# A change to a kernel

A Trainium2 kernel in raw Bass. Each change is traced through the code before it is run; then its result is given, and at the end why.

## The inputs

From the reference program:

~~~python
kernel_name = 'mk_flamingo_gated_d2_seqx_r4_1937d4'
~~~

The reference program's inputs, by name, type and shape:

~~~text
x: float32 [16, 256, 256]
ctx_1024: float32 [16, 77, 256]
mask_1x1xSxS2_fk0: float32 [1, 1, 256, 77]
mask_BxS2_bf0: bool [16, 77]
g_xattn: float32 [2]
g_ffn: float32 [2]
L0_xattn_Wq: float32 [256, 256]
L0_xattn_bq: float32 [256]
L0_xattn_Wk: float32 [256, 256]
L0_xattn_bk: float32 [256]
L0_xattn_Wv: float32 [256, 256]
L0_xattn_bv: float32 [256]
L0_xattn_Wp: float32 [256, 256]
L0_xattn_bp: float32 [256]
L0_ffn_gate_w: float32 [8, 256]
L0_ffn_w1: float32 [8, 256, 256]
L0_ffn_b1: float32 [8, 256]
L0_ffn_w2: float32 [8, 256, 256]
L0_ffn_b2: float32 [8, 256]
L0_ffn_w3: float32 [8, 256, 256]
L0_ffn_b3: float32 [8, 256]
L0_ffn_sw1: float32 [256, 256]
L0_ffn_sb1: float32 [256]
L0_ffn_sw2: float32 [256, 256]
L0_ffn_sb2: float32 [256]
L0_ffn_sw3: float32 [256, 256]
L0_ffn_sb3: float32 [256]
L1_xattn_Wq: float32 [256, 256]
L1_xattn_bq: float32 [256]
L1_xattn_Wk: float32 [256, 256]
L1_xattn_bk: float32 [256]
L1_xattn_Wv: float32 [256, 256]
L1_xattn_bv: float32 [256]
L1_xattn_Wo: float32 [256, 256]
L1_xattn_bo: float32 [256]
L1_xattn_ln1_g: float32 [256]
L1_xattn_ln1_b: float32 [256]
L1_xattn_W1: float32 [256, 1024]
L1_xattn_b1: float32 [1024]
L1_xattn_W2: float32 [1024, 256]
L1_xattn_b2: float32 [256]
L1_xattn_ln2_g: float32 [256]
L1_xattn_ln2_b: float32 [256]
L1_ffn_ln1_g: float32 [256]
L1_ffn_ln1_b: float32 [256]
L1_ffn_w1: float32 [1024, 256]
L1_ffn_b1: float32 [1024]
L1_ffn_ln2_g: float32 [1024]
L1_ffn_ln2_b: float32 [1024]
L1_ffn_w2: float32 [256, 1024]
L1_ffn_b2: float32 [256]
~~~

## The kernel

This version passes the check below. Parts that the changes do not touch are left out, as marked.

~~~python
import numpy as np
from contextlib import ExitStack
import concourse.bass as bass
from concourse import mybir
from concourse.alu_op_type import AluOpType as ALU
F32 = mybir.dt.float32
F32R = mybir.dt.float32r
U8 = mybir.dt.uint8
U32 = mybir.dt.uint32
I32 = mybir.dt.int32
ACT = mybir.ActivationFunctionType
AX = mybir.AxisListType
P = 128
BATCH, SEQ, DIM = 16, 256, 256
CTX = 77
CTXP = CTX + 1
HEADS, HD = 16, 16
# ... lines 18 to 21 left out
HPC = P // HD
VW = HD + 2
UNITS = KC * BT
PAIRS = HPC * CTXP
PC = -(-PAIRS // P)
# ... lines 27 to 58 left out
def heads_of(chunk):
    if chunk == 0:
        return 0, HPC
    first = chunk * P // CTXP
    return first, (min((chunk + 1) * P, PAIRS) - 1) // CTXP - first + 1
def column_of(chunk):
    return sum(heads_of(c)[1] for c in range(chunk)) * VW
def value_pieces():
    for h in range(HPC):
        pair, end = h * CTXP, (h + 1) * CTXP
        while pair < end:
            stop = min(end, (pair // P + 1) * P)
            yield h, pair - h * CTXP, stop - pair, pair // P, pair % P
            pair = stop
PIECES = len(list(value_pieces()))
def after(engine, semaphore, value):
    if not (isinstance(value, int) and value <= 0):
        engine.wait_ge(semaphore, value)
# ... lines 77 to 79 left out
        self.count = n + base
# ... lines 81 to 84 left out
def paired_blocks(engine, count, body, base=0, reach=1):
# ... lines 86 to 91 left out
def lay_out(i):
# ... lines 93 to 98 left out
    ctx = np.zeros((BATCH, P, KC, CTXP), np.float32)
# ... lines 100 to 134 left out
def flamingo_kernel(nc, d, out):
# ... lines 136 to 140 left out
    with root:
        def sb(scope, name, shape, dt=F32):
            return scope.enter_context(nc.sbuf_tensor("s_" + name, shape, dt))
        def sem(name):
            return root.enter_context(nc.semaphore(name))
        x = sb(root, "x", [P, TILES, DIM])
        ident = sb(root, "ident", [P, P])
        ones_r = sb(root, "ones_r", [P, P], F32R)
        ones = sb(root, "ones", [P, P])
        headmask = sb(root, "headmask", [P, HPC])
# ... lines 151 to 157 left out
        PSUM = root.enter_context(nc.psum_tensor("PSUM", [P, 8, 512], F32))
# ... lines 159 to 167 left out
        class AttentionSignals:
# ... lines 169 to 186 left out
            ln_rstd = sem("a_ln_rstd")
            ln_done = sem("a_ln_done")
            ln_kept = sem("a_ln_kept")
            xt_ps = sem("a_xt_ps")
            x_round = sem("a_x_round")
            x_split = sem("a_x_split")
            q_ps = sem("a_q_ps")
            q_round = sem("a_q_round")
            q_split = sem("a_q_split")
            kv_ps = sem("a_kv_ps")
            kv_done = sem("a_kv_done")
            k_rounded = sem("a_k_rounded")
            k_residue = sem("a_k_residue")
            kd_done = sem("a_kd_done")
            scores_ps = sem("a_scores_ps")
            max_done = sem("a_max_done")
            scores_read = sem("a_scores_read")
            exp_done = sem("a_exp_done")
            pt_ps = sem("a_pt_ps")
            pt_done = sem("a_pt_done")
            pv_ps = sem("a_pv_ps")
            sum_done = sem("a_sum_done")
            o_done = sem("a_o_done")
            ot_ps = sem("a_ot_ps")
            o_round = sem("a_o_round")
            o_split = sem("a_o_split")
            y_ps = sem("a_y_ps")
            y_done = sem("a_y_done")
            mixed = sem("a_mixed")
            slot_copied = sem("a_slot_copied")
            mask_cast = sem("a_mask_cast")
        class Attention(AttentionSignals):
            def __init__(self, stage, scope, sums=None, w_raw=None):
                self.stage = stage
                self.base = BATCH * stage
                n = f"a{stage}_"
                two = range(2)
                self.w_raw = w_raw if stage else sb(scope, n + "w_raw", [P, 4, MATRIX])
                self.w_hi = sb(scope, n + "w_hi", [P, 4, KC, DIM], F32R)
                self.w_lo = sb(scope, n + "w_lo", [P, 4, KC, DIM], F32R)
                self.bv = sb(scope, n + "bv", [CTXP, DIM])
                self.bias = sb(scope, n + "bias", [P, DIM])
                self.bias_parts = sb(scope, n + "bias_parts", [P, DIM], F32R)
                self.bq, self.bk = COL_BQ[stage], COL_BK[stage]
                self.mv = sb(scope, n + "mv", [P, BT, 2])
                self.stats = sb(scope, n + "stats", [P, BT, 6])
                self.var_eps = sb(scope, n + "var_eps", [P, BT])
                self.rstd = sb(scope, n + "rstd", [P, BT])
                self.xn = sb(scope, n + "xn", [P, BT, DIM])
                self.x_hi = sb(scope, n + "x_hi", [P, KC, SEQ], F32R)
                self.x_lo = sb(scope, n + "x_lo", [P, KC, SEQ], F32R)
                self.q_hi = [sb(scope, n + f"q_hi{z}", [P, KC, SEQ], F32R) for z in two]
                self.q_lo = [sb(scope, n + f"q_lo{z}", [P, KC, SEQ], F32R) for z in two]
                self.ctx = [sb(scope, n + f"ctx{z}", [P, KC, CTXP]) for z in two]
                self.ctx_hi = [sb(scope, n + f"ctx_hi{z}", [P, KC, CTXP], F32R) for z in two]
                self.ctx_lo = [sb(scope, n + f"ctx_lo{z}", [P, KC, CTXP], F32R) for z in two]
                self.k = sb(scope, n + "k", [P, KC, CTXP])
                self.k_round = sb(scope, n + "k_round", [P, KC, CTXP], F32R)
                self.k_rest = sb(scope, n + "k_rest", [P, KC, CTXP])
                self.kd_hi = [sb(scope, n + f"kd_hi{z}", [P, KC, HPC, CTXP], F32R) for z in two]
                self.kd_lo = [sb(scope, n + f"kd_lo{z}", [P, KC, HPC, CTXP], F32R) for z in two]
                self.v = [sb(scope, n + f"v{z}", [CTXP, HEADS, VW]) for z in two]
                self.v_diagonal = [sb(scope, n + f"v_diagonal{z}", [P, KC, column_of(PC)]) for z in two]
                self.pairs = [sb(scope, n + f"prob{z}", [P, PC, P]) for z in two]
                self.prob = [t[:].rearrange("p c n -> p (c n)")[:, 0:PAIRS].rearrange("p (h n) -> p h n", n=CTXP) for t in self.pairs]
                self.row_max = [sb(scope, n + f"row_max{z}", [P, HPC]) for z in two]
                self.prob_t = [sb(scope, n + f"prob_t{z}", [P, PC, P]) for z in two]
                self.row_sum = [sb(scope, n + f"row_sum{z}", [P, HPC, 1]) for z in two]
                self.o = [sb(scope, n + f"o{z}", [P, BT, DIM]) for z in two]
                self.o_hi = sb(scope, n + "o_hi", [P, KC, SEQ], F32R)
                self.o_lo = sb(scope, n + "o_lo", [P, KC, SEQ], F32R)
                if stage == 0:
                    self.mask_raw = sb(scope, n + "mask_raw", [P, BT, CTXP])
                    self.mask = sb(scope, n + "mask", [P, BT, CTXP], F32R)
                    self.ident = sb(scope, n + "ident", [P, P], F32R)
                else:
                    self.slot = [sb(scope, n + f"slot{z}", [P, BT, 2], U32) for z in two]
                    self.rows = sb(scope, n + "rows", [P, BT, 2, DIM])
                    self.mask_u8 = sb(scope, n + "mask_u8", [P, BATCH, CTX], U8)
                    late_sums = sums[:, TILES // 2:, :].rearrange("p t c -> p (t c)")
# ... lines 267 to 274 stand in the diff
            return x[:, bass.ds(BT * b.n, BT), :]
        def split_bias(dve, bias, parts, split, count):
            dve.tensor_tensor(bias[:], bias[:], parts[:].bitcast(F32), ALU.subtract).then_inc(split, 1)
            dve.wait_ge(split, count + 1)
            dve.tensor_scalar(bias[:], bias[:], ident[:, 1:2], None, ALU.mult).then_inc(split, 1)
            dve.wait_ge(split, count + 2)
            dve.scalar_tensor_tensor(parts[:], parts[:].bitcast(F32), ident[:, 0:1], bias[:], ALU.mult, ALU.add).then_inc(split, 1)
        def attention_on_vector(dve, a, z_kept, additive_mask, next_stats=None, next_norm=None):
            def weight_residues():
                for n, i in enumerate(WA_ORDER):
                    dve.wait_ge(a.w_round, 4 * a.stage + n + 1)
                    dve.tensor_tensor(a.w_lo[:, i].rearrange("p k n -> p (k n)"), a.w_raw[:, i],
                                      a.w_hi[:, i].bitcast(F32).rearrange("p k n -> p (k n)"),
                                      ALU.subtract).then_inc(a.w_split, 1)
            def mix(b, s):
                if s == 0:
                    dve.wait_ge(a.rows_in[b.z], 16 * 2 * BT * (b.half + 1))
                else:
                    dve.wait_ge(a.mixed, 2 * b.n + 1)
                for t in range(BT):
                    xt = x[:, bass.ds(BT * b.n + t, 1), :].rearrange("p o c -> p (o c)")
                    last = dve.scalar_tensor_tensor(xt, a.rows[:, t, s, :],
                                                    weight[:, bass.ds(BT * b.n + t, 1), s:s + 1].rearrange("p o c -> p (o c)"),
                                                    xt, ALU.mult, ALU.add)
                last.then_inc(a.mixed, 1)
                if s == 1:
                    dve.wait_ge(a.mixed, 2 * b.n + 2)
            def ln_stats(b):
                if a.stage == 0:
                    dve.wait_ge(a.x_in[b.z], 16 * (b.half + 1))
                for t in range(BT):
                    last = dve.bn_stats(a.stats[:, t, :], x[:, bass.ds(BT * b.n + t, 1), :])
                last.then_inc(a.bn_done, 1)
            def ln_aggregate(b):
                if isinstance(b.n, int):
                    dve.wait_ge(a.bn_done, b.count + 1)
                for t in range(BT):
                    last = dve.bn_aggr(a.mv[:, t, :], a.stats[:, t, :])
                last.then_inc(a.ln_stats, 1)
            def ln_apply(b):
                dve.wait_ge(a.ln_rstd, b.count + 1)
                after(dve, a.xt_ps, b.count)
                if a.stage == 1:
                    after(dve, a.ln_kept, b.n)
                for t in range(BT):
                    last = dve.tensor_scalar(a.xn[:, t, :], x[:, bass.ds(BT * b.n + t, 1), :].rearrange("p o c -> p (o c)"),
                                             a.mv[:, t, 0:1], a.rstd[:, t:t + 1], ALU.subtract, ALU.mult)
                last.then_inc(a.ln_done, 1)
            def x_residue(b):
                dve.wait_ge(a.x_round, b.count + 1)
                dve.tensor_tensor(a.x_lo[:].rearrange("p k n -> p (k n)"), a.misc,
                                  a.x_hi[:].bitcast(F32).rearrange("p k n -> p (k n)"),
                                  ALU.subtract).then_inc(a.x_split, 1)
            def q_residue(b):
                dve.wait_ge(a.q_round, b.count + 1)
                for m in range(KC):
                    last = dve.scalar_tensor_tensor(a.q_lo[b.z][:, m, :], a.misc[:, m * SEQ:(m + 1) * SEQ],
                                                    cols[:, a.bq + m:a.bq + m + 1],
                                                    a.q_hi[b.z][:, m, :].bitcast(F32), ALU.add, ALU.subtract)
                last.then_inc(a.q_split, 1)
            def keys_values(b):
                dve.wait_ge(a.kv_ps, b.count + 1)
                after(dve, a.kd_done, b.count)
                after(dve, a.v_spread[b.z], 16 * PIECES * (b.half + a.base // 2))
                dve.tensor_tensor(a.k[:], a.misc[:, 0:KC * CTXP].rearrange("p (k n) -> p k n", k=KC),
                                  cols[:, a.bk:a.bk + KC].unsqueeze(2).broadcast_to([P, KC, CTXP]), ALU.add)
                dve.tensor_tensor(a.v[b.z][:, :, 0:HD],
                                  a.misc[0:CTXP, DIM:2 * DIM].rearrange("p (h n) -> p h n", n=HD),
                                  a.bv[:].rearrange("p (h n) -> p h n", n=HD),
                                  ALU.add).then_inc(a.kv_done, 1)
            def scores_and_max(j):
                return (a.scores[:, j % 2, :, 0:HPC // 2 * CTXP].rearrange("p c (h n) -> p c h n", n=CTXP),
                        a.row_max[j % 2][:].rearrange("p (c h) -> p c h", c=2))
            def score_max(b, j):
                s, mx = scores_and_max(j)
                dve.wait_ge(a.scores_ps, UNITS * b.count + j + 1)
                dve.tensor_reduce(mx, s, AX.X, ALU.max).then_inc(a.max_done, 1)
            def less_max(b, j):
                u = UNITS * b.count + j
                s, mx = scores_and_max(j)
                dve.wait_ge(a.max_done, u + 1)
                after(dve, a.pt_ps, u - 1)
                dve.tensor_tensor(a.prob[j % 2].rearrange("p (c h) n -> p c h n", c=2), s,
                                  mx.unsqueeze(3).broadcast_to([P, 2, HPC // 2, CTXP]),
                                  ALU.subtract).then_inc(a.scores_read, 1)
            def normalise(b, j):
# ... lines 361 to 363 left out
                dve.reciprocal(a.row_sum[j % 2][:], a.o_ps[:, :, HD:HD + 1]).then_inc(a.sum_done, 1)
                dve.wait_ge(a.sum_done, u + 1)
                dve.tensor_tensor(a.o[b.z][:, qt, m * P:(m + 1) * P].rearrange("p (h n) -> p h n", n=HD),
                                  a.o_ps[:, :, 0:HD], a.row_sum[j % 2][:].broadcast_to([P, HPC, HD]),
                                  ALU.mult).then_inc(a.o_done, 1)
            def o_residue(b):
                dve.wait_ge(a.o_round, b.count + 1)
                dve.tensor_tensor(a.o_lo[:].rearrange("p k n -> p (k n)"), a.o_t_bank,
                                  a.o_hi[:].bitcast(F32).rearrange("p k n -> p (k n)"),
                                  ALU.subtract).then_inc(a.o_split, 1)
# ... lines 374 to 395 left out
                additive_mask()
                for s in range(2):
                    mix(first, s)
                ln_stats(first)
                ln_aggregate(first)
                ln_apply(first)
            keys_values(first)
            x_residue(first)
            q_residue(first)
            if a.stage == 1:
                for s in range(2):
                    mix(second, s)
            ln_stats(second)
            ln_aggregate(second)
            dve.wait_ge(a.bias_round, a.stage + 1)
            split_bias(dve, a.bias, a.bias_parts, a.bias_split, 3 * a.stage)
            def body(b, behind, ahead):
                mixing = ahead > 1 and a.stage == 1
                score_max(b, 0)
                less_max(b, 0)
                if behind:
                    normalise(b.last(), 2)
                if ahead:
                    ln_apply(b.next())
                    keys_values(b.next())
                score_max(b, 1)
                less_max(b, 1)
                if behind:
                    normalise(b.last(), 3)
                if ahead:
                    x_residue(b.next())
                score_max(b, 2)
                normalise(b, 0)
                less_max(b, 2)
                if mixing:
                    mix(b.next().next(), 0)
                elif ahead > 1:
                    ln_stats(b.next().next())
                if behind:
                    o_residue(b.last())
                if mixing:
                    mix(b.next().next(), 1)
                if ahead:
                    q_residue(b.next())
                score_max(b, 3)
                less_max(b, 3)
                normalise(b, 1)
                if mixing:
                    ln_stats(b.next().next())
                    dve.wait_ge(a.bn_done, b.count + 3)
                if behind:
                    residual(b.last())
                if ahead > 1:
                    ln_aggregate(b.next().next())
            paired_blocks(dve, BATCH, body, a.base, 3)
            final = Block(BATCH - 1, 1, (BATCH - 2) // 2, a.base)
            normalise(final, 2)
            if next_stats:
                next_stats()
            normalise(final, 3)
            o_residue(final)
            if next_norm:
                next_norm()
            residual(final)
        def attention_on_scalar(act, a):
            def x_rounded(b):
                act.wait_ge(a.xt_ps, b.count + 1)
                after(act, a.q_ps, b.count)
                act.activation(a.x_hi[:].rearrange("p k n -> p (k n)"), a.misc, ACT.Copy).then_inc(a.x_round, 1)
            def q_rounded(b):
                act.wait_ge(a.q_ps, b.count + 1)
                for m in range(KC):
                    last = act.activation(a.q_hi[b.z][:, m, :], a.misc[:, m * SEQ:(m + 1) * SEQ], ACT.Identity,
                                          bias=cols[:, a.bq + m:a.bq + m + 1])
                last.then_inc(a.q_round, 1)
            def exponential(b, j):
                act.wait_ge(a.scores_read, UNITS * b.count + j + 1)
                act.activation(a.prob[j % 2], a.prob[j % 2], ACT.Exp,
                               scale=HD ** -0.5).then_inc(a.exp_done, 1)
            def transposed(b, j):
# ... lines 476 to 482 stand in the diff
            act.wait_ge(consts_done, 1)
            x_rounded(Block(0, 0, 0, a.base))
            q_rounded(Block(0, 0, 0, a.base))
            def body(b, behind, ahead):
                if behind:
                    transposed(b.last(), 3)
                exponential(b, 0)
                transposed(b, 0)
                exponential(b, 1)
                if ahead:
                    x_rounded(b.next())
                transposed(b, 1)
                if behind:
                    o_rounded(b.last())
                exponential(b, 2)
                if ahead:
                    q_rounded(b.next())
                exponential(b, 3)
                transposed(b, 2)
            paired_blocks(act, BATCH, body, a.base)
            final = Block(BATCH - 1, 1, (BATCH - 2) // 2, a.base)
            transposed(final, 3)
            o_rounded(final)
        def product(pe, ps, pairs, start=True, stop=True):
            n = len(pairs)
            for i, (lh, ll, rh, rl) in enumerate(pairs):
                pe.matmul(ps, lh, rh, start=start and i == 0, stop=False, skip_group_check=not start)
                pe.matmul(ps, ll, rh, start=False, stop=False, skip_group_check=not start)
                last = pe.matmul(ps, lh, rl, start=False, stop=stop and i == n - 1, skip_group_check=not start)
            return last
        def attention_on_tensor(pe, a):
            WQ, WK, WV, WP = range(4)
            def keys_values(b):
                pe.wait_ge(a.ctx_split, b.count + 1)
                after(pe, a.y_done, b.count - 1)
                for m in range(KC):
                    product(pe, a.misc[:, m * CTXP:(m + 1) * CTXP],
                            [(a.w_hi[:, WK, k, m * P:(m + 1) * P], a.w_lo[:, WK, k, m * P:(m + 1) * P],
                              a.ctx_hi[b.z][:, k, :], a.ctx_lo[b.z][:, k, :]) for k in range(KC)])
                product(pe, a.misc[0:CTXP, DIM:2 * DIM],
                        [(a.ctx_hi[b.z][:, k, :], a.ctx_lo[b.z][:, k, :], a.w_hi[:, WV, k, :], a.w_lo[:, WV, k, :])
                         for k in range(KC)]).then_inc(a.kv_ps, 1)
            def transpose_x(b):
                pe.wait_ge(a.ln_done, b.count + 1)
                pe.wait_ge(a.kv_done, b.count + 1)
                for k in range(KC):
                    for t in range(BT):
                        last = pe.transpose(a.misc[:, k * SEQ + t * P:k * SEQ + (t + 1) * P],
                                            a.xn[:, t, k * P:(k + 1) * P], ident[:])
                last.then_inc(a.xt_ps, 1)
            def queries(b):
                pe.wait_ge(a.x_split, b.count + 1)
                for m in range(KC):
                    last = product(pe, a.misc[:, m * SEQ:(m + 1) * SEQ],
                                   [(a.w_hi[:, WQ, k, m * P:(m + 1) * P], a.w_lo[:, WQ, k, m * P:(m + 1) * P],
                                     a.x_hi[:, k, :], a.x_lo[:, k, :]) for k in range(KC)])
                last.then_inc(a.q_ps, 1)
            def score(b, j):
                u = UNITS * b.count + j
                m, qt = j // BT, j % BT
# ... lines 543 to 548 stand in the diff
                    heads = slice(c * HPC // 2, (c + 1) * HPC // 2)
                    ps = a.scores[:, j % 2, c, 0:HPC // 2 * CTXP].rearrange("p (h n) -> p h n", n=CTXP)
                    product(pe, ps, [(q_hi, q_lo, a.kd_hi[b.z][:, m, heads, :], a.kd_lo[b.z][:, m, heads, :])],
                            stop=False)
                    if a.stage == 0:
                        lhs, mask = a.ident[:], a.mask[:, qt, :].unsqueeze(1)
                    else:
                        lhs, mask = ones_r[:], a.mask[:, bass.ds(b.n, 1), :]
                    last = pe.matmul(ps, lhs, mask.broadcast_to([mask.shape[0], HPC // 2, CTXP]),
                                     start=False, stop=True)
                last.then_inc(a.scores_ps, 1)
            def transpose_prob(b, j):
                u = UNITS * b.count + j
# ... lines 562 to 575 stand in the diff
                    first, heads = heads_of(c)
                    at = column_of(c)
                    last = pe.matmul(a.o_ps[:, first:first + heads, :], a.prob_t[j % 2][:, c, :],
                                     a.v_diagonal[b.z][:, j // BT, at:at + heads * VW].rearrange("p (h n) -> p h n", n=VW),
                                     start=c == 0, stop=c == PC - 1, skip_group_check=True)
                last.then_inc(a.pv_ps, 1)
            def transpose_o(b, later):
                pe.wait_ge(a.o_done, UNITS * (b.count + 1) + later)
                for k in range(KC):
                    for t in range(BT):
                        last = pe.transpose(a.o_t_bank[:, k * SEQ + t * P:k * SEQ + (t + 1) * P],
                                            a.o[b.z][:, t, k * P:(k + 1) * P], ident[:])
                last.then_inc(a.ot_ps, 1)
            def project(b, ahead):
                pe.wait_ge(a.o_split, b.count + 1)
                if ahead:
                    pe.wait_ge(a.q_split, b.count + 3)
                else:
                    pe.wait_ge(a.y_done, b.count + 1)
                for t in range(BT):
                    ps = a.misc[:, t * DIM:(t + 1) * DIM]
                    product(pe, ps, [(a.o_hi[:, k, t * P:(t + 1) * P], a.o_lo[:, k, t * P:(t + 1) * P],
                                      a.w_hi[:, WP, k, :], a.w_lo[:, WP, k, :]) for k in range(KC)], stop=False)
                    last = pe.matmul(ps, ones_r[:], a.bias_parts[:], start=False, stop=True)
                last.then_inc(a.y_ps, 1)
            first = Block(0, 0, 0, a.base)
            if a.stage == 0:
                pe.wait_ge(pool_const, 9)
            pe.wait_ge(a.w_split, 4 * a.stage + 2)
            keys_values(first)
            transpose_x(first)
            pe.wait_ge(a.w_split, 4 * (a.stage + 1))
            queries(first)
            pe.wait_ge(consts_done, 1)
            pe.wait_ge(a.y_done, a.base + 1)
            pe.wait_ge(a.mask_done, a.stage + 1)
            pe.wait_ge(a.v_ones, 2 + 3 * a.stage)
            def body(b, behind, ahead):
                score(b, 0)
                if behind:
                    weigh_values(b.last(), 2)
                    transpose_prob(b.last(), 3)
                score(b, 1)
                if ahead:
                    keys_values(b.next())
                if behind:
                    weigh_values(b.last(), 3)
                transpose_prob(b, 0)
                if ahead:
                    transpose_x(b.next())
                score(b, 2)
                weigh_values(b, 0)
                transpose_prob(b, 1)
                score(b, 3)
                if behind:
                    transpose_o(b.last(), 1)
                if ahead:
                    queries(b.next())
                weigh_values(b, 1)
                transpose_prob(b, 2)
                if behind:
                    project(b.last(), ahead)
                else:
                    pe.wait_ge(a.bias_split, 3 * (a.stage + 1))
            paired_blocks(pe, BATCH, body, a.base)
            final = Block(BATCH - 1, 1, (BATCH - 2) // 2, a.base)
            weigh_values(final, 2)
            transpose_prob(final, 3)
            weigh_values(final, 3)
            transpose_o(final, 0)
            project(final, False)
        def attention_on_gpsimd(pool, a, z_kept, side_job):
            def split_context(b):
                pool.wait_ge(a.ctx_in[b.z], 16 * (b.half + a.base // 2 + 1))
                after(pool, a.kv_ps, b.count - 1)
                pool.tensor_tensor(a.ctx_hi[b.z][:], a.ctx[b.z][:], one([P, KC, CTXP]), ALU.mult).then_inc(a.ctx_round, 1)
                pool.wait_ge(a.ctx_round, b.count + 1)
                pool.tensor_tensor(a.ctx_lo[b.z][:], a.ctx[b.z][:], a.ctx_hi[b.z][:].bitcast(F32),
                                   ALU.subtract).then_inc(a.ctx_split, 1)
            def inverse_std(b):
# ... lines 656 to 664 left out
            def diagonal_keys(b):
                pool.wait_ge(a.kv_done, b.count + 1)
                pool.tensor_tensor(a.k_round[:], a.k[:], one([P, KC, CTXP]), ALU.mult).then_inc(a.k_rounded, 1)
# ... lines 668 to 671 left out
                hm = headmask[:].unsqueeze(2).broadcast_to([P, HPC, CTXP])
                for part, kd in ((a.k, a.kd_hi), (a.k_rest, a.kd_lo)):
                    for m in range(KC):
                        last = pool.tensor_tensor(kd[b.z][:, m], part[:, m, :].unsqueeze(1).broadcast_to([P, HPC, CTXP]),
# ... lines 676 to 693 left out
            for z in range(2):
                pool.memset(a.v[z][:], 1.0)
                pool.memset(a.pairs[z][:], 0.0)
# ... lines 697 to 730 left out
        class Mixture(TokenSignals):
            def __init__(self, scope):
# ... lines 733 to 773 left out
                self.up_ps = PSUM[:, 0:2, :].rearrange("p g (o n) -> p g o n", o=KC)
                self.tile_up_ps = PSUM[:, 0:2, :]
                self.xt_bank = PSUM[:, 2, :].rearrange("p (k n) -> p k n", k=KC)
                self.ht_bank = PSUM[:, 3, 0:DIM].rearrange("p (k n) -> p k n", k=KC)
                self.y_ps_bank = PSUM[:, 4, :].rearrange("p (t c) -> p t c", c=DIM)
                self.logits = PSUM[:, 5, 0:TILES * EXPERTS].rearrange("p (t e) -> p t e", e=EXPERTS)
                self.norm_bank = [PSUM[:, 6 + z, :].rearrange("p (k n) -> p k n", k=KC) for z in two]
                self.rank_ps = PSUM[:, 6, 0:TILES * EXPERTS].rearrange("p (e t) -> p e t", t=TILES)
                self.total_ps = PSUM[:, 7, 0:TILES * EXPERTS].rearrange("p (e t) -> p e t", t=TILES)
# ... lines 783 to 909 left out
        def mixture_on_scalar(act, m):
            act.wait_ge(a0.y_done, BATCH + 1)
            act.wait_ge(m.small_in, 64)
            act.activation(m.bias_parts[:], m.bias[:], ACT.Copy).then_inc(m.small_round, 1)
            def norm_copied(b, behind, ahead):
                act.wait_ge(m.xt_ps, b.n + 1)
                after(act, m.logits_ps, b.n - 1)
                act.activation(m.h[b.z][:], m.norm_bank[b.z], ACT.Copy).then_inc(m.x_round, 1)
# ... lines 918 to 920 left out
            def shared_rounded(b):
                act.wait_ge(m.t_ps, b.n + 1)
                act.activation(m.x_hi[b.z][:], m.xt_bank, ACT.Copy).then_inc(m.t_round, 1)
            shared_rounded(Block(0, 0, 0))
            def shared(b, behind, ahead):
# ... lines 926 to 934 left out
                act.activation(m.h_hi[b.z][:], m.h[b.z][:], ACT.Copy).then_inc(m.h_round, 1)
            paired_blocks(act, BATCH, shared)
            def x_rounded(g, j):
                act.wait_ge(m.t_ps, SHARED + GROUP * g.n + j + 1)
                act.activation(m.x_hi[j % 2][:, :, 0:P], m.xt_bank[:, :, 0:P], ACT.Copy).then_inc(m.t_round, 1)
# ... lines 940 to 942 left out
            def h_rounded(g, j):
                act.wait_ge(m.ht_ps, GROUP * g.n + j + 1)
                act.activation(m.h_hi[j % 2][:, :, 0:P], m.ht_bank, ACT.Copy).then_inc(m.h_round, 1)
            def output(g, j):
# ... lines 947 to 949 left out
                act.activation(m.tile_y[g.z][:, j, :], m.y_ps_bank[:, 0], ACT.Copy).then_inc(m.y_done, 1)
# ... lines 951 to 1110 left out
        def mixture_on_tensor(pe, m):
# ... lines 1112 to 1114 left out
            def transpose_normed(b, bank):
                tokens = m.xn[:, BT * b.n:BT * (b.n + 1), :]
                for k in range(KC):
                    for t in range(BT):
                        last = pe.transpose(bank[:, k, t * P:(t + 1) * P], tokens[:, t, k * P:(k + 1) * P], ident[:])
# ... lines 1120 to 1173 left out
            def transpose_x(g, j):
# ... lines 1175 to 1177 left out
                for k in range(KC):
                    last = pe.transpose(m.xt_bank[:, k, 0:P], m.tile_x[g.z][:, j, k * P:(k + 1) * P], ident[:])
# ... lines 1180 to 1185 left out
            def up(g, j, w):
# ... lines 1187 to 1189 left out
                ps = m.tile_up_ps[:, j % 2, :]
                pe.matmul(ps, m.choice_of(g, j), m.bias_parts[:, 0:2 * DIM], start=True, stop=False, skip_group_check=True)
                product(pe, ps, [(m.x_hi[j % 2][:, k, 0:P], m.x_lo[j % 2][:, k, 0:P], part(w, 2 * k), part(w, 2 * k + 1))
                                 for k in range(KC)], start=False).then_inc(m.up_done, 1)
            def transpose_h(g, j):
# ... lines 1195 to 1197 left out
                for k in range(KC):
                    last = pe.transpose(m.ht_bank[:, k], m.h[j % 2][:, 0, k * P:(k + 1) * P], ident[:])
# ... lines 1200 to 1231 left out
        class FeedForward(ParameterSignals):
            def __init__(self, scope, w_raw):
# ... lines 1234 to 1239 left out
                self.up_ps = PSUM[:, 0:4, :]
                self.y_ps_bank = PSUM[:, 4:6, :]
                self.xt_bank = PSUM[:, 6:8, :]
# ... lines 1243 to 1276 left out
        def ffn_on_scalar(act, f):
            ternary_first = Block(0, 0, 0, w.base)
            def tokens_rounded(b):
                act.wait_ge(f.xt_ps, b.count + 1)
                act.activation(f.x_hi[b.z][:], f.xt_bank, ACT.Copy).then_inc(f.x_round, 1)
# ... lines 1282 to 1291 left out
            act.activation(f.bias_parts[:], f.bias[:], ACT.Copy).then_inc(f.bias_round, 1)
            act.activation(f.out_g[:], f.norm2[:, 0], ACT.Copy, scale=gates[:, 1:2])
            act.activation(f.out_b[:], f.norm2[:, 1], ACT.Copy, scale=gates[:, 1:2]).then_inc(f.const_done, 1)
            def body(b, behind, ahead):
                for m in range(HC):
# ... lines 1297 to 1302 left out
                    act.activation(f.h_hi[m % 4][:], f.h[m % 4][:], ACT.Copy).then_inc(f.h_round, 1)
# ... lines 1304 to 1440 left out
        def ffn_on_tensor(pe, f):
            w1 = [both[:, 0:KC * HID].rearrange("p (k n) -> p k n", k=KC) for both in (ffn_hi, ffn_lo)]
            w2 = [both[:, KC * HID:].rearrange("p (k n) -> p k n", k=HC) for both in (ffn_hi, ffn_lo)]
            def transpose_x(b):
                pe.wait_ge(f.ln_done, b.count + 1)
                after(pe, f.x_split, b.count)
                for k in range(KC):
                    for t in range(MT):
                        last = pe.transpose(f.xt_bank[:, k, t * P:(t + 1) * P], f.x1[b.z][:, t, k * P:(k + 1) * P], ident[:])
# ... lines 1450 to 1493 left out
        class Ternary(ParameterSignals):
# ... lines 1495 to 1540 left out
            def work_buffers(self, work):
# ... lines 1542 to 1562 left out
                self.up_ps = PSUM[:, 0:4, :].rearrange("p (z b) n -> p z b n", z=2)
                self.ht_bank = PSUM[:, 4:6, :]
                self.y_bank = PSUM[:, 6, 0:DIM]
                self.xt_bank = PSUM[:, 7, :]
                self.rows_ps_bank = PSUM[:, 6:8, 0:DIM]
                self.total = PSUM[:, 7, 0:2]
# ... lines 1569 to 1594 left out
        def ternary_rows_on_scalar(act, w):
            for n, col in enumerate((COL_G2, COL_T2)):
                last = act.activation(w.rows_hi[:, n], cols[:, col:col + HC].unsqueeze(2).broadcast_to([P, HC, P]), ACT.Copy)
            last.then_inc(w.rows_round, 1)
            act.wait_ge(w.bias_scaled, 1)
            act.activation(w.b1_parts[:], w.b1[:], ACT.Copy).then_inc(w.bias_round, 1)
        def ternary_rows_on_vector(dve, w):
# ... lines 1602 to 1609 left out
            dve.tensor_scalar(w.b1[:], w.b1[:], ident[:, 1:2], None, ALU.mult).then_inc(w.bias_scaled, 1)
            dve.wait_ge(w.bias_scaled, 3)
            dve.scalar_tensor_tensor(w.b1_parts[:], w.b1_parts[:].bitcast(F32), ident[:, 0:1], w.b1[:], ALU.mult,
# ... lines 1613 to 1619 left out
        def x_rounded(act, w, b):
            act.wait_ge(w.x_affine, KC * (b.n + 1))
            act.activation(w.x_hi[b.z][:], w.xa[:], ACT.Copy).then_inc(w.x_round, 1)
        def ternary_on_scalar(act, w):
# ... lines 1624 to 1631 left out
            def rounded(b, t):
# ... lines 1633 to 1635 left out
                act.activation(w.h_hi[t % 2][:], w.ht_bank.rearrange("p b (k n) -> p (b k) n", n=P),
                               ACT.Copy).then_inc(w.h_round, 1)
# ... lines 1638 to 1770 left out
        def ternary_transpose(pe, w, b, k):
# ... lines 1772 to 1774 left out
            for t in range(MT):
                last = pe.transpose(w.xt_bank[:, t * P:(t + 1) * P], w.xn[:, t, k * P:(k + 1) * P], ident[:])
            last.then_inc(w.xk_ps, 1)
        def ternary_on_tensor(pe, w):
            w1 = w.code[:, 0].rearrange("p (k n) -> p k n", k=KC)
            w2 = w.code[:, 1].rearrange("p (k n) -> p k n", k=HC)
            def up(b, t):
# ... lines 1782 to 1784 left out
                for c in range(2):
                    n = slice(c * 512, (c + 1) * 512)
                    ps = w.up_ps[:, t % 2, c]
                    pe.matmul(ps, ones_r[:], w.b1_parts[:, n], start=True, stop=False)
                    for k in range(KC):
                        pe.matmul(ps, w.x_hi[b.z][:, k, part], w1[:, k, n], start=False, stop=False)
                        last = pe.matmul(ps, w.x_lo[b.z][:, k, part], w1[:, k, n], start=False, stop=k == KC - 1)
                last.then_inc(w.up_done, 1)
            def transpose_h(b, t):
# ... lines 1794 to 1798 left out
                for k in range(HC):
                    last = pe.transpose(w.ht_bank[:, k // 4, k % 4 * P:(k % 4 + 1) * P], w.gh[t % 2][:, k * P:(k + 1) * P], ident[:])
# ... lines 1801 to 1877 left out
        def _(sp):
# ... lines 1879 to 1884 left out
            def spread(a, b):
                sp.wait_ge(a.x_split, b.count + 1)
                values = a.v[b.z][:].rearrange("k (m h) n -> k m h n", m=KC)
                for h, key, keys, c, row in value_pieces():
                    at = column_of(c) + (h - heads_of(c)[0]) * VW
                    sp.dma_start(a.v_diagonal[b.z][row:row + keys, :, at:at + VW],
# ... lines 1891 to 1938 left out
        def _(pool):
            pool.memset(ident[:], 0.0).then_inc(pool_const, 1)
# ... lines 1941 to 1947 left out
            pool.affine_select(out=ident[:], in_=ident[:], compare_op=ALU.not_equal, fill=1.0, base=0,
                               pattern=[[-1, P]], channel_multiplier=1).then_inc(pool_const, 1)
            pool.affine_select(out=headmask[:], in_=headmask[:], compare_op=ALU.is_ge, fill=0.0, base=0,
                               pattern=[[-HD, HPC]], channel_multiplier=1).then_inc(pool_const, 1)
            pool.wait_ge(pool_const, 8)
            pool.affine_select(out=headmask[:], in_=headmask[:], compare_op=ALU.is_ge, fill=0.0, base=HD - 1,
                               pattern=[[HD, HPC]], channel_multiplier=-1).then_inc(pool_const, 1)
# ... lines 1955 to 1976 left out
        def _(act):
# ... lines 1978 to 1980 left out
            act.dma_start(a0.bv[:], d["bv"][0].partition_broadcast(CTXP)).then_inc(a0.small_in, 16)
# ... lines 1982 to 1987 left out
            act.activation(ones_r[:], ones[:], ACT.Copy).then_inc(consts_done, 1)
            for n, i in enumerate(WA_ORDER):
                act.wait_ge(a0.w_in[i], 16)
                act.activation(a0.w_hi[:, i].rearrange("p k n -> p (k n)"), a0.w_raw[:, i], ACT.Copy).then_inc(a0.w_round, 1)
                if n == 1:
                    act.wait_ge(consts_in, 32)
                    act.wait_ge(a0.small_in, 32)
                    act.activation(a0.bias_parts[:], a0.bias[:], ACT.Copy).then_inc(a0.bias_round, 1)
# ... lines 1996 to 1999 left out
            act.dma_start(a1.bv[:], d["bv"][1].partition_broadcast(CTXP)).then_inc(a1.small_in, 16)
# ... lines 2001 to 2004 left out
            for n, i in enumerate(WA_ORDER):
                act.wait_ge(a1.w_in[i], 32)
                act.activation(a1.w_hi[:, i].rearrange("p k n -> p (k n)"), a1.w_raw[:, i], ACT.Copy).then_inc(a1.w_round, 1)
                if n == 0:
                    act.wait_ge(a1.small_in, 64)
                    act.activation(a1.bias_parts[:], a1.bias[:], ACT.Copy).then_inc(a1.bias_round, 1)
# ... lines 2011 to 2014 left out
        def _(dve):
            dve.wait_ge(pool_const, 9)
            dve.tensor_copy(a0.ident[:], ident[:]).then_inc(a0.y_done, 1)
# ... lines 2018 to 2051 left out
~~~

## The check

Each version is built for the chip and then run in the instruction-level simulator with its race detector on. The run must end, and the outputs must be finite and agree with the reference within bounds. A version can fail by a data race, a semaphore race, a deadlock, NaN or inf, wrong values, a read of memory that it has not written, or a refusal by the build. The simulator fills memory that was never written with NaN and refuses most reads of bytes that still belong to an earlier tile.

## Change 1, to the kernel above

~~~diff
--- before.py
+++ after.py
@@ -267,8 +267,9 @@
                     self.mask_raw = late_sums[:, 0:BATCH * CTXP].rearrange("p (b n) -> p b n", n=CTXP)
                     self.mask = sb(scope, n + "mask", [P, BATCH, CTXP], F32R)
                 self.scores = PSUM[:, 0:4, :].rearrange("p (b c) n -> p b c n", b=2)
-                self.prob_t_ps = PSUM[:, 4:6, :].rearrange("p c (h n) -> p (c h) n", n=P)[:, 0:PC]
-                self.o_ps = PSUM[:, 6, 0:HPC * VW].rearrange("p (h n) -> p h n", n=VW)
+                self.prob_t_ps = PSUM[:, 4, :].rearrange("p (c n) -> p c n", n=P)
+                self.prob_t_last = [self.scores[:, z, 1, HPC // 2 * CTXP:HPC // 2 * CTXP + P] for z in two]
+                self.o_ps = PSUM[:, 5, 0:HPC * VW].rearrange("p (h n) -> p h n", n=VW)
                 self.o_t_bank = PSUM[:, 6, :]
                 self.misc = PSUM[:, 7, :]
         def tiles(b):
@@ -476,7 +477,8 @@
                 u = UNITS * b.count + j
                 act.wait_ge(a.pt_ps, u + 1)
                 after(act, a.pv_ps, u - 1)
-                act.activation(a.prob_t[j % 2][:], a.prob_t_ps, ACT.Copy).then_inc(a.pt_done, 1)
+                act.activation(a.prob_t[j % 2][:, PC - 1], a.prob_t_last[j % 2], ACT.Copy)
+                act.activation(a.prob_t[j % 2][:, 0:PC - 1], a.prob_t_ps, ACT.Copy).then_inc(a.pt_done, 1)
             def o_rounded(b):
                 act.wait_ge(a.ot_ps, b.count + 1)
                 act.activation(a.o_hi[:].rearrange("p k n -> p (k n)"), a.o_t_bank, ACT.Copy).then_inc(a.o_round, 1)
@@ -543,6 +545,7 @@
                 pe.wait_ge(a.kd_done, b.count + 1)
                 pe.wait_ge(a.q_split, b.count + 1)
                 after(pe, a.scores_read, u - 1)
+                after(pe, a.pt_done, u - 1)
                 q_hi = a.q_hi[b.z][:, m, qt * P:(qt + 1) * P]
                 q_lo = a.q_lo[b.z][:, m, qt * P:(qt + 1) * P]
                 for c in range(2):
@@ -562,14 +565,13 @@
                 pe.wait_ge(a.exp_done, u + 1)
                 after(pe, a.pt_done, u)
                 for c in range(PC):
-                    last = pe.transpose(a.prob_t_ps[:, c, :], a.pairs[j % 2][:, c, :], ident[:])
+                    ps = a.prob_t_ps[:, c, :] if c < PC - 1 else a.prob_t_last[j % 2]
+                    last = pe.transpose(ps, a.pairs[j % 2][:, c, :], ident[:])
                 last.then_inc(a.pt_ps, 1)
             def weigh_values(b, j):
                 u = UNITS * b.count + j
                 pe.wait_ge(a.pt_done, u + 1)
                 after(pe, a.o_done, u)
-                if j == 1:
-                    after(pe, a.o_split, b.count)
                 if j == 0:
                     pe.wait_ge(a.v_spread[b.z], 16 * PIECES * (b.half + a.base // 2 + 1))
                 for c in range(PC):
~~~

### Trace

1. Hunks in order.
 - PSUM views: `prob_t_ps` shrinks from banks 4-5 to bank 4. New `prob_t_last[z]` lies in `scores`. `o_ps` moves from bank 6 to bank 5. `o_t_bank` stays on bank 6 and `misc` on bank 7.
 - `transposed`: one ACT copy becomes two, with the `pt_done` increment on the second.
 - `score`: gains `after(pe, a.pt_done, u - 1)`.
 - `transpose_prob`: chunk PC-1 goes to `prob_t_last[j % 2]`.
 - `weigh_values`: the `j == 1` wait on `o_split` is removed.

2. Shapes. HPC = 128/16 = 8, VW = 18, PAIRS = 8*78 = 624, PC = 5. SEQ = 256 gives two tiles and the code uses four units per block. Bank 4 viewed as `(c n)` with n=128 gives [P,4,P], and `a.prob_t[..][:, 0:PC - 1]` is [P,4,P]. `a.prob_t[..][:, PC - 1]` is [P,P]. `prob_t_last` takes columns 312 to 440, 128 of them, inside 512. `scores` is viewed "(b c)", so index [z,1] is bank 1 for z=0 and bank 3 for z=1. The comprehension uses `self.scores`, assigned above it, and `two`, a local. In `transpose_prob`, c = 0..3 index four slots and c = 4 uses the new view. No index leaves its range. ACT reading fp32 PSUM and PE transposing into one bank are both legal.

3. Are all bytes of the fifth chunk written before ACT reads? `pairs` has 640 columns, of which 624 come from `less_max` and `exponential`. Columns 624..639 come from `pool.memset(a.pairs[z][:], 0.0)`, a line unchanged here. The transpose writes all 128x128 elements of `prob_t_last`, and `transposed` waits `pt_ps` >= u+1. The bytes are written.

4. Does the transpose of unit u into bank 1 or 3 meet DVE still reading scores u there? `transpose_prob` waits `exp_done` >= u+1; `exponential` waits `scores_read` >= u+1; that increment sits on `less_max`, the last reader, while `score_max` precedes it through `max_done`. For u=0, bank 1: DVE is finished before PE writes. For u=1, DVE may be active on banks 2-3 while unit 0's transpose goes to bank 1, a different bank. No collision there.

5. Does a later score overwrite the fifth chunk before ACT copies it? Unit u+2 is the next score in that bank. Its new wait is `pt_done` >= (u+2)-1 = u+1, which is exactly the copy of unit u. Trips: u=0 and u=1 skip; u=2 needs 1; u=3 needs 2; block 1's unit 4 needs 3; unit 5 needs 4. In stage 1, unit 64 needs 63, and stage 0 ended at 64. The last, unit 127, needs 126. DVE's read of scores u+2 follows `scores_ps` and so follows ACT's read of the same bank too.

6. Is the opposite issue order possible, score u+2 issued ahead of transpose u? PE's body order is score 0, transpose (last,3), score 1, transpose 0, score 2, transpose 1, score 3, transpose 2. Score (b,2) follows transpose 0; score (b,3) follows transpose 1; score (b+1,0) follows transpose 2; score (b+1,1) follows transpose (b,3). Each new wait therefore names an increment whose PE producer has been issued.

7. Can the new wait close a cycle through ACT?
 - Score (b,2) needs `transposed(b,0)`. ACT runs before it `transposed(last,3)`, needing `pv_ps` from weigh (last,1), and `exponential(b,0)`, needing score 0. All are issued.
 - Score (b,3) needs `transposed(b,1)`, behind `exponential(b,1)` and `x_rounded(next)`. The latter needs `xt_ps` from `transpose_x(next)`, issued before score 2, and that needs DVE's `ln_apply` and `keys_values`, placed before `score_max(b,1)`. None asks for score 3.
 - Score (b+1,0) needs `transposed(b,2)`, behind `o_rounded(last)`, `exponential(b,2)`, `q_rounded(next)` and `exponential(b,3)`. Their producers `transpose_o(last,1)`, `queries(next)` and score (b,3) are all in body b. DVE's `o_residue` and `q_residue` ahead of `less_max(b,3)` need those same products. `transposed(b,2)` also needs `pv_ps` >= 4b+1, given by weigh (b,0).
 - Score (b+1,1) needs `transposed(b,3)`, first in ACT's next body, with weigh (b,1) already issued.
 The first, middle and last blocks give no circle.

8. Do the two copies with a single increment leave `prob_t` chunk 4 unordered against `weigh_values`? The unincremented copy is issued first. The Trainium skill's TensorE and PSUM pages call ScalarE's queue strict FIFO, and engine-attached updates fire on completion. Both copies are disjoint in memory, and the later copy's increment covers the earlier one. The write into `prob_t[j % 2]` by either copy follows the `pv_ps` >= u-1 wait placed before both. The bank 1/3 read is likewise covered by `pt_done`.

9. Reuse of bank 4: transpose u waits `pt_done` >= u, hence unit u-1 has been copied. For u=1 that is 1. The fifth chunk of unit u-2 is covered by the same count. Closed.

10. Accumulation bits. The skill's PSUM page says a `first_mm` write clears bits over a whole bank x quadrant. The transpose into bank 1 comes after score u ended with `stop=True`, and score u+2 reopens that bank with `start=True`. No partial sum is open in it between. In bank 5 the c==0 matmul spans all eight heads, 144 columns, and starts; chunks 1-4 accumulate onto it with nothing else written to bank 5 between them.

11. The removed `o_split` wait kept PE's weigh off bank 6 while DVE read `o_t_bank`. With `o_ps` in bank 5 that conflict is gone. Did it also guard the next `transpose_o`? `project(b-1)` waits `o_split` >= count(b-1)+1 at the end of body b, and `transpose_o(b)` is issued only in body b+1. ACT's bank-6 read precedes DVE's by `o_round`. `o_hi` is rewritten after `ot_ps`, whose transposes follow the previous project on PE, and the skill says matmuls complete in program order. `o_lo` follows `o_round`. Nothing else hung on that wait.

12. `o_ps` in bank 5: weigh u waits `o_done` >= u, so DVE's reciprocal and multiply for u-1 are over. ACT never touches bank 5 in attention now. DVE's `normalise` wait itself stands in omitted lines 361-363, which are unchanged.

13. Stage borders. Mixture uses bank 5 for `logits`, bank 3 for `ht_bank`. Attention's last bank 5 read is `normalise(final,3)`, before `o_residue(final)`, and `project(final)` waits that `o_split`; subsequent PE writes follow. ACT's final bank 3 read precedes `pt_done`, needed by weigh (final,3). Entering attention 1, bank 5 is first written at weigh, later than the transpose which formerly wrote it; banks 1 and 3 are entered first by score as before. Mixture's and feed-forward's own waits are partly left out and cannot be checked fully.

14. Weighing: no fault is found. The riskiest access is `prob_t_last` sharing a score bank, closed by `after(pe, a.pt_done, u - 1)` in `score` for later writers and by `exp_done` for earlier readers. Remaining doubt lies in unseen stage-border lines. The forecast is a pass.

Verdict before the run: it passes the check (chance of passing: 90 in 100).

### Result

The version passed the check.

## Why change 1 passed

A near version failed with a data race:

~~~text
PsumBankConflict: PSUM bank conflict (core 0): DVE READ(PSUM) and the earlier PE WRITE(PSUM) both use PSUM bank 5, partitions 0-31, and nothing orders them: the earlier instruction is PE instruction #95 and engine DVE is only synchronized with PE instructions through #90.
Prior Instruction I-5771 :  PE Matmult out=[dt.float32@PSUM_set+2560:[[4096, 128], [1, 128]]] in=[dt.float32@s_ident_set:[[128, 128], [1, 128]], dt.float32@s_a0_prob1_set+512:[[640, 128], [1, 128]]] start_tensor_calc=True stop_tensor_calc=True is_transpose=True tile_size=(128, 128) tile_position=(0, 0)  update:S[a_pt_ps]++1
[cut]
~~~

From that version to this one:

~~~diff
--- before.py
+++ after.py
@@ -268,6 +268,7 @@
                     self.mask = sb(scope, n + "mask", [P, BATCH, CTXP], F32R)
                 self.scores = PSUM[:, 0:4, :].rearrange("p (b c) n -> p b c n", b=2)
-                self.prob_t_ps = PSUM[:, 4:6, :].rearrange("p c (h n) -> p (c h) n", n=P)[:, 0:PC]
-                self.o_ps = PSUM[:, 5, P:P + HPC * VW].rearrange("p (h n) -> p h n", n=VW)
+                self.prob_t_ps = PSUM[:, 4, :].rearrange("p (c n) -> p c n", n=P)
+                self.prob_t_last = [self.scores[:, z, 1, HPC // 2 * CTXP:HPC // 2 * CTXP + P] for z in two]
+                self.o_ps = PSUM[:, 5, 0:HPC * VW].rearrange("p (h n) -> p h n", n=VW)
                 self.o_t_bank = PSUM[:, 6, :]
                 self.misc = PSUM[:, 7, :]
@@ -477,5 +478,6 @@
                 act.wait_ge(a.pt_ps, u + 1)
                 after(act, a.pv_ps, u - 1)
-                act.activation(a.prob_t[j % 2][:], a.prob_t_ps, ACT.Copy).then_inc(a.pt_done, 1)
+                act.activation(a.prob_t[j % 2][:, PC - 1], a.prob_t_last[j % 2], ACT.Copy)
+                act.activation(a.prob_t[j % 2][:, 0:PC - 1], a.prob_t_ps, ACT.Copy).then_inc(a.pt_done, 1)
             def o_rounded(b):
                 act.wait_ge(a.ot_ps, b.count + 1)
@@ -544,4 +546,5 @@
                 pe.wait_ge(a.q_split, b.count + 1)
                 after(pe, a.scores_read, u - 1)
+                after(pe, a.pt_done, u - 1)
                 q_hi = a.q_hi[b.z][:, m, qt * P:(qt + 1) * P]
                 q_lo = a.q_lo[b.z][:, m, qt * P:(qt + 1) * P]
@@ -563,5 +566,6 @@
                 after(pe, a.pt_done, u)
                 for c in range(PC):
-                    last = pe.transpose(a.prob_t_ps[:, c, :], a.pairs[j % 2][:, c, :], ident[:])
+                    ps = a.prob_t_ps[:, c, :] if c < PC - 1 else a.prob_t_last[j % 2]
+                    last = pe.transpose(ps, a.pairs[j % 2][:, c, :], ident[:])
                 last.then_inc(a.pt_ps, 1)
             def weigh_values(b, j):
~~~

The rule, from the PSUM skill page, is that two engines may not use one bank × quadrant at once, even at disjoint columns.

The near version broke it. `PSUM_set+2560` is 5 × 512, the start of bank 5, and `s_a0_prob1_set+512` is chunk 4 of an odd unit. That transpose wrote columns 0 to 127, while `o_ps` began at column P in the same bank. The message names only a DVE read; likely it is `normalise` reading `o_ps`. `weigh_values(b, 0)` is followed by `transpose_prob(b, 1)`, whose waits on `exp_done` and `pt_done` say nothing about `o_done`.

In the passing version the printed attention code has PE write bank 5 only in `weigh_values`, behind `after(pe, a.o_done, u)`. The fifth chunk lies in bank 1 or 3, beside its own unit's scores. The transpose follows DVE's reads through `scores_read` and `exp_done`. The next score in that bank, unit u+2, waits `after(pe, a.pt_done, u - 1)`, which for it means u+1, ACT's copy of unit u. That increment sits on the second copy, and ScalarE's queue is strict FIFO.

In the kernel before the change, chunk 4 also used bank 5, but `o_ps` was in bank 6, which kept them apart.

The trace in hindsight. Steps 4, 5 and 12 decided it: DVE leaves the score bank before the transpose, unit u+2 waits `pt_done` ≥ u+1, and weigh u waits `o_done` ≥ u. Step 11 rightly found that moving `o_ps` off bank 6 made the removed `o_split` wait needless. 

Steps 12 and 13 leaned on left-out lines, those of `normalise` and of the mixture and feed-forward waits. The pass settles the doubt at the stage borders for the simulator; on a chip it is not run.

To carry over. When a PSUM view moves to share a bank with other data, list every engine that touches that bank and find a wait ordering each pair, since disjoint columns do not separate them. Then check that the next writer of the bank waits for the last reader of the moved data.
